# A change to a kernel

A Trainium2 kernel in raw Bass. Each change is traced through the code before it is run; then its result is given, and at the end why.

## The inputs

The reference program's inputs, by name, type and shape:

~~~text
x: float32 [6250, 128]
src: int32 [106250]
dst: int32 [106250]
edge_type_4: int32 [106250]
edge_weight: float32 [106250]
L0_gnn_W: float32 [128, 128]
L0_gnn_b: float32 [128]
L1_gnn_W1: float32 [4, 256, 128]
L1_gnn_b1: float32 [4, 128]
L1_gnn_W2: float32 [4, 128, 128]
L1_gnn_b2: float32 [4, 128]
L1_gnn_W_ih: float32 [384, 128]
L1_gnn_W_hh: float32 [384, 128]
L1_gnn_b_ih: float32 [384]
L1_gnn_b_hh: float32 [384]
~~~

## The kernel

This version passes the check below. Parts that the changes do not touch are left out, as marked.

~~~python
from contextlib import ExitStack
import numpy as np
import concourse.bass as bass
from concourse import mybir
from concourse.alu_op_type import AluOpType as ALU
F32 = mybir.dt.float32
BF16 = mybir.dt.bfloat16
I32 = mybir.dt.int32
ACT = mybir.ActivationFunctionType
AX = mybir.AxisListType.X
P = 128
WIN = 32
GT = 4
PR = 2
GP = GT // PR
NG = 4
UT = GT * NG
CW = 125
LAG = 3
FAR = 1.0e6
EPS = 1e-5
MAGIC = 12582912.0
def gnn_program(nc, x, src, dst, etype, eweight, W0, b0, W1, b1, W2, b2, Wih, Whh, bih, bhh, out):
    N, D = x.shape
    E = src.shape[0]
    T = W1.shape[0]
    KEYS = WIN * T
    NCH = N // CW
    NTILE = -(-E // P)
    NB = -(-NTILE // UT)
    NT = NB * UT
    NBLK = 4
    PB = NT // PR // NBLK
    NCOL = NT + UT
    NW = -(-N // WIN)
    NPAD = NW * WIN
    LASTB = NPAD - WIN
    PIECES = ((0, 16), (16, 32), (32, NCH))
    NPC = len(PIECES)
    assert NBLK * PB * PR == NT and PB <= P
    assert D == P and KEYS == P and NCH * CW == N and CW <= P
    h0_tab = nc.dram_tensor("h0_tab", [N, D], F32).ap()
# ... lines 43 to 49 left out
    q_rows = q_tab.rearrange("n (t d) -> (n t) d", t=T)
    with ExitStack() as ctx:
        def sb(name, shape, dt=F32):
# ... lines 53 to 59 stand in the diff
        A0 = 2 * NPAD
        def tmp(n, dt=F32):
            t = accs[0:PB, A0 + n * ECOL:A0 + (n + 1) * ECOL]
# ... lines 63 to 65 left out
        dst_i, src_i, typ_i = tmp(0, I32), tmp(1, I32), tmp(2, I32)
        w_a, src_a, typ_a, rel_a, key_a, src4_a, cap_a = (tmp(n) for n in range(3, 10))
        HT = 3
        edge0 = sb("edge0", [P, 3 * NT])
        rel_t, typ_t, w_t = (edge0[:, k * NT:(k + 1) * NT] for k in range(3))
# ... lines 71 to 75 left out
        base_i = sb("base_i", [PB, NBLK + 1], I32)
        oct_f = sb("oct_f", [PB, 4])
        tile_no = sb("tile_no", [PB, NBLK])
# ... lines 79 to 85 stand in the diff
        b0bc = sb("b0bc", [P, D])
        nought = sb("nought", [P, 1])
        flag_i = sb("flag_i", [1, 1], I32)
        ident = sb("ident", [P, P])
        ones = sb("ones", [P, P])
        iota = sb("iota", [P, KEYS])
        w0t = sb("w0t", [P, D])
# ... lines 93 to 101 left out
        G = sb("G", [P, NG, GT, D])
# ... lines 103 to 118 left out
        st = sb("st", [P, 3, T * D])
        h1b = sb("h1b", [P, 3, CW])
        h1s = h1b[:, 0, :]
        g_more = sb("g_more", [P, 2, GT, D])
# ... lines 123 to 128 left out
        LIN = NCH * D
        x_rows = accs[0:CW, 0:LIN].rearrange("p (c d) -> p c d", d=D)
        TG = [(c, min(4, NCH - c)) for c in range(0, NCH, 4)]
# ... lines 132 to 135 left out
        x_lin = x.rearrange("(p c) d -> p c d", p=CW)
        h0_lin = h0_tab.rearrange("(p c) d -> p c d", p=CW)
        x_mod = x.rearrange("(c p) d -> p c d", p=CW)
        HALVES = (slice(0, 112), slice(112, CW))
        cntb = sb("cntb", [T + 1, 2, CW])
# ... lines 141 to 154 stand in the diff
            return accs[:, F0 + k * TO * FW:F0 + (k + 1) * TO * FW].rearrange("p (t f) -> p t f", f=FW)
        def ones_of(k):
            return accs[:, k * TO * CW:(k + 1) * TO * CW].rearrange("p (t n) -> p t n", n=CW)
# ... lines 158 to 167 stand in the diff
        def q_st(k):
            return (st[0:CW, 2, :], hot_st[:, 1, :])[k]
# ... lines 170 to 178 left out
        pb = [ctx.enter_context(nc.psum_tensor(f"bank{i}", [P, 512], F32)) for i in range(8)]
        s = {n: sem("s_" + n) for n in (
            "dst_in src_in typ_in w_in w0_in w0_set bias_in wload w12_in pads const qpad zero wT sets "
            "step scan flagsum oct rows_out masks prep baseout basein "
            "rel_go pstep floats rel_in keys_in key16_in key_st preT preC wrap x_again "
            "stats0 sqrt0 norm0_a norm0_d norm0_p zeroed xs_pad tab tab_t tab_c tab_m tab_e "
# ... lines 185 to 196 stand in the diff
        class Steps:
            def __init__(self, key, names, ahead=1):
                self.sem, self.names, self.m, self.ahead = s[key], names.split(), len(names.split()), ahead
            def start(self, eng):
                eng.sem_inc(self.sem, self.ahead * self.m)
            def at(self, name, c, back=0):
                return c * self.m + ((self.ahead - back) * self.m + self.names.index(name) + 1)
            def wait(self, eng, name, c, back=0):
                eng.wait_ge(self.sem, self.at(name, c, back))
            def done(self, ins):
                ins.then_inc(self.sem, 1)
        MD = Steps("mid_d", "x1 stats mean eps inv twice half rstd h q")
        MA = Steps("mid_a", "sums cnt x1 sqrt hT p zero")
        MP = Steps("mid_p", "agg hT p q")
        UD = Steps("upd_d", "rh pre diff zdiff new out")
        UA = Steps("upd_a", "agg r z n")
        UP = Steps("upd_p", "agg gates outT")
# ... lines 214 to 221 left out
        def bcast(ap, n):
            return ap.unsqueeze(2).to_broadcast([ap.shape[0], ap.shape[1], n])
        def mid(ap, n):
            return ap.unsqueeze(1).to_broadcast([ap.shape[0], n, ap.shape[1]])
        def load_edges(eng, ap, to, pads, ev):
            flat = to.rearrange("p g e -> p (g e)")
            eng.dma_start(flat[0:LR, :], ap[0:LR * OCT].rearrange("(p e) -> p e", e=OCT)).then_inc(s[ev], 16)
            eng.wait_ge(s["pads"], pads)
# ... lines 230 to 236 stand in the diff
        WLOADS = 4 * 16
# ... lines 238 to 253 stand in the diff
            eng.dma_start(b2s[:, :], b2).then_inc(s["w12_in"], 16)
            eng.wait_ge(s["prep"], 5)
            with nc.allow_non_contiguous_dma(reason="one column of 104 numbers"):
                eng.dma_start(base_tab[0:NT // PR].rearrange("(p g) -> p g", p=PB), base_i[:, 0:NBLK]).then_inc(s["baseout"], 16)
                eng.dma_start(base_tab[NT // PR:].rearrange("(p a) -> p a", a=1), base_i[:, NBLK:]).then_inc(s["baseout"], 16)
            eng.wait_ge(s["baseout"], 32)
            eng.dma_start(base_row[:, :], base_tab.rearrange("(a n) -> a n", a=1)).then_inc(s["basein"], 16)
            eng.wait_ge(s["qpad"], 1)
# ... lines 262 to 267 stand in the diff
            eng.dma_start(b1r[:, :], b1.rearrange("(a t) d -> a (t d)", a=1).to_broadcast([P, T * D])).then_inc(s["bias_in"], 16)
            eng.wait_ge(s["const"], 5)
# ... lines 270 to 284 left out
        def act_turned(eng, ks):
            for k in ks:
                n = TG[k][1]
                eng.wait_ge(s["tab_t"], k + 1)
                if k >= 4:
                    eng.wait_ge(s["tab_m"], k - 3)
                eng.activation(hot_rows[:, k % 4, 0:n * CW], pb[k % 2][:, 0:n * CW], ACT.Relu).then_inc(s["tab_c"], 1)
# ... lines 292 to 294 left out
        def act_root(eng, b):
            cols = slice(*PIECES[b])
            eng.wait_ge(s["stats0"], 3 * b + 1)
            eng.activation(sd0[:, cols], var0[:, cols], ACT.Sqrt).then_inc(s["sqrt0"], 1)
        def act_edges(eng, arrays):
            for n in arrays:
                to = (src_t, typ_t, rel_t, w_t, src4_t, key_t)[n]
                eng.wait_ge(s["preT"], n + 1)
                b = EDGE_BANK[n]
                half = NT // 2
                HK = NBLK * PR // 2
                for k in range(2):
                    ins = eng.activation(
                        to[:, 0:NT].rearrange("e (p k) -> e k p", k=2 * HK)[:, k * HK:(k + 1) * HK, :],
                        pb[b + k][:, 0:half].rearrange("e (k p) -> e k p", k=HK), ACT.Copy)
                ins.then_inc(s["preC"], 1)
# ... lines 311 to 321 left out
        def pe_table(eng):
            def turn(k):
                c, n = TG[k]
                i = next(i for i, (a, b) in enumerate(PIECES) if a <= c < b)
                for q in ("norm0_a", "norm0_d", "norm0_p"):
                    eng.wait_ge(s[q], i + 1)
                if k >= 2:
                    eng.wait_ge(s["tab_c"], k - 1)
                for j in range(n):
                    ins = eng.transpose(pb[k % 2][:, j * CW:(j + 1) * CW], x_rows[:, c + j, :], ident[0:CW, 0:CW])
                ins.then_inc(s["tab_t"], 1)
            def times_w0(k):
                eng.wait_ge(s["tab_c"], k + 1)
                if k >= 2:
                    eng.wait_ge(s["tab_e"], k - 1)
                for j in range(TG[k][1]):
                    ins = eng.matmul(pb[2 + k % 2][0:CW, j * D:(j + 1) * D], hot_rows[:, k % 4, j * CW:(j + 1) * CW], w0t[:, :],
# ... lines 339 to 344 stand in the diff
                if k:
# ... lines 346 to 364 stand in the diff
                b = EDGE_BANK[n]
                for k in range(NBLK * PR):
                    c = k * PB % (NT // 2)
                    ins = eng.transpose(pb[b + 2 * k // (NBLK * PR)][:, c:c + PB],
                                        a[:, k // PR, k % PR * P:(k % PR + 1) * P], ident[0:PB, 0:PB])
                ins.then_inc(s["preT"], 1)
        def pool_prologue(eng):
            eng.memset(ones[:, :], 1.0).then_inc(s["const"], 1)
            eng.wait_ge(s["const"], 1)
            eng.affine_select(out=ident[:, :], in_=ones[:, :], compare_op=ALU.is_equal, fill=0.0, base=0,
                              pattern=[[-1, P]], channel_multiplier=1).then_inc(s["const"], 1)
            eng.iota(iota[:, :], [[1, KEYS]], base=0, channel_multiplier=0,
                     allow_small_or_imprecise_dtypes=True).then_inc(s["const"], 1)
            eng.iota(part[:, :], [[0, 1]], base=0, channel_multiplier=1, allow_small_or_imprecise_dtypes=True)
            eng.iota(tile_no[:, :], [[PR, NBLK]], base=0, channel_multiplier=PR * NBLK,
                     allow_small_or_imprecise_dtypes=True).then_inc(s["const"], 1)
# ... lines 381 to 389 stand in the diff
            ins.then_inc(s["step"], 1)
            eng.wait_ge(s["step"], in_order[0])
        def dve_pads(eng):
            eng.memset(dst_i[LR:PB, :, :], int(FAR)).then_inc(s["pads"], 1)
            eng.memset(src_i[LR:PB, :, :], 0).then_inc(s["pads"], 1)
            eng.memset(typ_i[LR:PB, :, :], 0).then_inc(s["pads"], 1)
            eng.memset(w_a[LR:PB, :, :], 0.0).then_inc(s["pads"], 1)
        def dve_scan(eng):
            eng.wait_ge(s["const"], 4)
            eng.wait_ge(s["dst_in"], EDGES_IN)
# ... lines 400 to 407 left out
            eng.tensor_tensor(bad[:, 0, :], base_f[:, :], late[:, :], ALU.is_lt)
            eng.tensor_tensor(bad[:, 1, :], low[:, :], base_f[:, :], ALU.is_lt)
            eng.tensor_scalar(bad[:, 3, :], top[:, :], oct_f[:, 0:1], float(CW) - 0.5, ALU.subtract, ALU.is_gt)
# ... lines 411 to 416 stand in the diff
        def dve_octets(eng):
            seq(eng, eng.tensor_scalar(oct_f[:, 2:3], oct_f[:, 1:2], float(CW), None, ALU.mult))
            seq(eng, eng.tensor_tensor(oct_f[:, 3:4], oct_f[:, 0:1], oct_f[:, 2:3], ALU.subtract))
            eng.tensor_scalar(oct_d[:, :], ident[0:PB, 0:PB], oct_f[:, 3:4], None, ALU.mult).then_inc(s["oct"], 1)
        def dve_flag(eng):
            eng.wait_ge(s["flagsum"], 1)
            seq(eng, eng.tensor_scalar(badp[:, 0:1], pb[4][:, 0:1], 0.5, None, ALU.is_gt))
            eng.tensor_copy(flag_i[:, :], badp[0:1, 0:1]).then_inc(s["prep"], 1)
            eng.tensor_scalar(badp[:, 1:2], badp[:, 0:1], -1.0, 1.0, ALU.mult, ALU.add).then_inc(s["prep"], 1)
            eng.wait_ge(s["prep"], 2)
            eng.tensor_scalar(base_f[:, :], base_f[:, :], badp[0:PB, 1:2], None, ALU.mult).then_inc(s["prep"], 1)
            seq(eng, eng.tensor_scalar(oct_f[:, 1:3], oct_f[:, 1:3], badp[0:PB, 1:2], None, ALU.mult))
            eng.tensor_copy(base_i[:, NBLK:NBLK + 1], oct_f[:, 1:2]).then_inc(s["prep"], 1)
            eng.wait_ge(s["prep"], 3)
            eng.tensor_copy(base_i[:, 0:NBLK], base_f[:, :]).then_inc(s["prep"], 1)
            eng.tensor_scalar(oct_f[:, 3:4], badp[0:PB, 1:2], float(CW), None, ALU.mult).then_inc(s["rel_go"], 1)
        def dve_masks(eng):
# ... lines 434 to 449 stand in the diff
            eng.wait_ge(s["floats"], 2)
            eng.scalar_tensor_tensor(src4_a, src_a, float(T), typ_a, ALU.mult, ALU.add).then_inc(s["keys_in"], 1)
            seq(eng, eng.tensor_tensor(cap_a, dst_i, bcast(base_f[:, :], PR * P), ALU.subtract))
            eng.scalar_tensor_tensor(key_a, cap_a, float(T), typ_a, ALU.mult, ALU.add).then_inc(s["keys_in"], 1)
            eng.scalar_tensor_tensor(key16.rearrange("p (g e) -> p g e", g=NBLK), cap_a, float(T), typ_a,
                                     ALU.mult, ALU.add).then_inc(s["key16_in"], 1)
        def dve_gate_bias(eng):
            eng.wait_ge(s["sets"], 1)
# ... lines 458 to 484 left out
        def dve_stats(eng, b):
            eng.wait_ge(s_x[b], 32)
            for c in range(*PIECES[b]):
                ins = eng.bn_stats(xstats[:, c, :], x_rows[:, c, :])
            seq(eng, ins)
        def dve_variance(eng, b):
            cols = slice(*PIECES[b])
            sh, va, r = shift0[:, cols], var0[:, cols], rs0[:, cols]
            mean_e, m2_e, mean_o, m2_o = (xstats[:, cols, i] for i in (1, 2, 4, 5))
            eng.tensor_tensor(sh, mean_e, mean_o, ALU.add)
            eng.tensor_tensor(va, m2_e, m2_o, ALU.add)
            seq(eng, eng.tensor_tensor(r, mean_e, mean_o, ALU.subtract))
            seq(eng, eng.scalar_tensor_tensor(r, r, 0.25, r, ALU.mult, ALU.mult))
            seq(eng, eng.scalar_tensor_tensor(va, va, 1.0 / D, r, ALU.mult, ALU.add))
            eng.tensor_scalar(va, va, EPS, None, ALU.add).then_inc(s["stats0"], 1)
        def dve_scales(eng, b):
            cols = slice(*PIECES[b])
            sh, va, r, q = shift0[:, cols], var0[:, cols], rs0[:, cols], sd0[:, cols]
            eng.wait_ge(s["sqrt0"], b + 1)
            seq(eng, eng.reciprocal(r, q))
            seq(eng, eng.tensor_tensor(r, r, va, ALU.mult))
            seq(eng, eng.tensor_tensor(q, r, q, ALU.add))
            seq(eng, eng.reciprocal(r, q))
            eng.scalar_tensor_tensor(sh, sh, -1.0, r, ALU.mult, ALU.mult).then_inc(s["stats0"], 1)
            eng.tensor_scalar(q, r, 2.0, None, ALU.mult).then_inc(s["stats0"], 1)
        def act_normalize(eng, b):
            eng.wait_ge(s["stats0"], 3 * b + 3)
            for c in shares(b)[0]:
                ins = eng.activation(x_rows[:, c, :], x_rows[:, c, :], ACT.Relu, bias=shift0[:, c:c + 1], scale=sd0[:, c:c + 1])
            ins.then_inc(s["norm0_a"], 1)
# ... lines 515 to 520 left out
        def dve_normalize(eng, b):
            scaled(eng, b, shares(b)[1]).then_inc(s["norm0_d"], 1)
        def pool_normalize(eng, b):
            scaled(eng, b, shares(b)[2]).then_inc(s["norm0_p"], 1)
        def dve_table(eng, ks):
            eng.wait_ge(s["bias_in"], 32)
            for k in ks:
                n = TG[k][1]
# ... lines 529 to 534 stand in the diff
            for k, (c, n) in enumerate(TG):
                eng.wait_ge(s["tab_e"], k + 1)
                for h in HALVES:
                    eng.dma_start(h0_lin[h, c:c + n, :], table_rows(k)[h]).then_inc(s["tab"], 16)
        X_AGAIN = 2 * NPC * 16
        def layer(eng, step, chunk, sweep_start=None, sweep_end=None):
# ... lines 541 to 566 left out
        def pairs_in(eng, key, g, back=0, p=0):
            eng.wait_ge(s[key], g.pair + (RING * GP - back * GP + p))
        def bases(eng, pair, many, top=LASTB):
# ... lines 570 to 580 left out
        def l0_pool(eng):
# ... lines 582 to 599 left out
        def l0_dve(eng):
            eng.sem_inc(s["hot0"], RING)
            eng.sem_inc(s["acc0"], RING * GP)
# ... lines 603 to 607 left out
            def hots(g):
                cols = bass.ds(g.col, GT)
# ... lines 610 to 631 left out
                    eng.tensor_tensor(a, o[0:T + 1, 256 + p * WIN:256 + (p + 1) * WIN], a, ALU.add).then_inc(s["acc0"], 1)
# ... lines 633 to 654 left out
        def l0_act(eng):
# ... lines 656 to 660 left out
            def chunk(c, pairs, k):
                cols = bass.ds(c * CW, CW)
# ... lines 663 to 684 left out
        def l0_pe(eng):
# ... lines 686 to 725 left out
        def l0_sp(eng):
# ... lines 727 to 743 left out
        def l1_pool(eng):
# ... lines 745 to 764 left out
        def l1_sp(eng):
# ... lines 766 to 789 left out
        def l1_dve(eng):
# ... lines 791 to 849 left out
        def l1_act(eng):
# ... lines 851 to 886 left out
        def l1_pe(eng):
# ... lines 888 to 952 left out
        def ready(c):
            return NG * (c + LAG)
        def chunk_at(g, after):
# ... lines 956 to 997 stand in the diff
                    ins = eng.bn_stats(stats2[0:CW, k, :], xs[0:CW, 2 * p + k, 0:D])
                seq(eng, ins)
# ... lines 1000 to 1002 left out
                eng.tensor_scalar(var2, var2, EPS, None, ALU.add).then_inc(s["c_var"], 1)
            def normalize(p):
# ... lines 1005 to 1015 left out
                ins.then_inc(s["c_nrm"], 1)
            def q_out(p):
                eng.wait_ge(s["c_q"], p + 1)
                eng.wait_ge(s["st_q"], p * 32 + 16)
                for k in range(2):
                    ins = eng.tensor_tensor(q_st(k), pb[PQ_BANK[k]][0:CW, :], b1r[0:CW, :], ALU.add)
                ins.then_inc(s["c_qe"], 1)
            def gather_sums(o, b):
# ... lines 1024 to 1061 stand in the diff
            def hidden(p):
                eng.wait_ge(s["c_hT"], p + 1)
# ... lines 1064 to 1072 stand in the diff
                if p == 0:
                    eng.wait_ge(s["key_st"], 16)
                part_c = accs[:, Z0 + p * ZW:min(Z0 + (p + 1) * ZW, NPAD * T)]
                eng.activation(part_c, nought[:, :].to_broadcast([P, part_c.shape[1]]), ACT.Copy)
                for k in range(2):
                    ins = eng.activation(p_st(k), pb[PQ_BANK[k]][0:CW, :], ACT.Copy)
# ... lines 1079 to 1100 stand in the diff
                if o >= 4:
                    eng.wait_ge(s["acc0"], o - 3)
                for t in range(TO):
# ... lines 1104 to 1117 stand in the diff
                if before is not None:
                    eng.wait_ge(s[before[0]], before[1])
                for k in range(2):
                    ins = eng.matmul(pb[PQ_BANK[k]][0:CW, :], h1_pair[:, k * CW:(k + 1) * CW],
                                     weights[:, :, :].rearrange("f t g -> f (t g)"), start=True, stop=True)
                ins.then_inc(s[done], 1)
# ... lines 1124 to 1129 stand in the diff
                    rows_of(p, w1b, ("c_pe", p + 1), "c_q")
                if (p := pair_at(o, P_P)) is not None:
                    rows_of(p, w1a, ("c_qe", p) if p else None, "c_p")
# ... lines 1133 to 1141 stand in the diff
                    c = 2 * p + k
                    eng.dma_start(p_tab[c * CW:(c + 1) * CW, :], p_st(k)).then_inc(s["st_p"], 16)
                eng.wait_ge(s["c_qe"], p + 1)
                for k in range(2):
                    c = 2 * p + k
                    eng.dma_start(q_tab[c * CW:(c + 1) * CW, :], q_st(k)).then_inc(s["st_q"], 16)
        def f1_pool(eng):
            eng.wait_ge(s["out0"], NOCT)
            eng.wait_ge(s["preC"], 5)
            eng.wait_ge(s["st_p"], ALL_STORED)
# ... lines 1152 to 1158 left out
        def f1_sp(eng):
# ... lines 1160 to 1185 left out
            def finished(c):
                eng.wait_ge(s["u_add"], c + 1)
                eng.dma_start(out[c * CW:(c + 1) * CW, :], o_st[0:CW, :]).then_inc(s["upd_st"], 16)
            for g in range(-2, STEPS1):
# ... lines 1190 to 1196 left out
                    node_rows(c)
                if (c := chunk_at(g, U_ST)) is not None:
# ... lines 1199 to 1205 stand in the diff
            def hots(g):
                if g >= NG:
# ... lines 1208 to 1213 left out
                eng.tensor_scalar(hotT[:, g % HT, :], key_rows[o % 2][:, half * GT * P:(half + 1) * GT * P], part[:, :], None,
                                  ALU.is_equal).then_inc(s["hot1"], 1)
# ... lines 1216 to 1223 left out
            def candidate(c):
# ... lines 1225 to 1228 left out
                eng.tensor_tensor(d, pb[7][:, 0:CW], d, ALU.add).then_inc(s["u_pre"], 1)
            def blend(c):
# ... lines 1231 to 1233 left out
                eng.tensor_tensor(d, d, n_, ALU.add).then_inc(s["u_new"], 1)
            def add_x(c):
                eng.wait_ge(s["u_out"], c + 1)
                eng.wait_ge(s["upd_st"], c * 16 + 16)
# ... lines 1238 to 1244 stand in the diff
                eng.wait_ge(s["out1"], g + 1)
                for p in range(GP):
# ... lines 1247 to 1249 left out
                    eng.tensor_tensor(a, pb[4 + g % 2][:, p * KEYS:(p + 1) * KEYS], a, ALU.add).then_inc(s["acc1"], 1)
# ... lines 1251 to 1264 left out
        def f1_act(eng):
# ... lines 1266 to 1294 left out
        def f1_pe(eng):
# ... lines 1296 to 1337 left out
            def turned(c):
                eng.wait_ge(s["u_new"], c + 1)
                if c:
                    eng.wait_ge(s["u_add"], c)
                eng.transpose(pb[0][0:CW, 0:D], d, ident[:, :]).then_inc(s["u_out"], 1)
# ... lines 1343 to 1353 left out
        def choose(eng, general, fast):
            eng.wait_ge(s["prep"], 1)
            flag = nc.values_load(flag_i[0:1, 0:1], engines=[eng.engine], min_val=0, max_val=1)
            with eng.If(flag):
                for f in general:
                    f(eng)
            with eng.Else():
                for f in fast:
                    f(eng)
        block = ctx.enter_context(nc.Block())
# ... lines 1364 to 1405 stand in the diff
            dve_scan(eng)
# ... lines 1407 to 1438 stand in the diff
    import concourse.bacc as bacc
    from concourse.bass_utils import run_bass_kernel_spmd
# ... lines 1441 to 1450 left out
~~~

## The check

Each version is built for the chip and then run in the instruction-level simulator with its race detector on. The run must end, and the outputs must be finite and agree with the reference within bounds. A version can fail by a data race, a semaphore race, a deadlock, NaN or inf, wrong values, a read of memory that it has not written, or a refusal by the build. The simulator fills memory that was never written with NaN and refuses most reads of bytes that still belong to an earlier tile.

## Change 1, to the kernel above

~~~diff
--- before.py
+++ after.py
@@ -53,7 +53,7 @@
             return ctx.enter_context(nc.sbuf_tensor(name, shape, dt))
         def sem(name):
             return ctx.enter_context(nc.semaphore(name))
-        xs = sb("xs", [P, NCH + 1, D + T])
+        xs = sb("xs", [P, NCH + 1, D + T + 1])
         accs = sb("accs", [P, NPAD * T])
         acc0 = accs[:, 0:NPAD]
         cnt = accs[0:T + 1, NPAD:2 * NPAD]
@@ -79,7 +79,7 @@
         late = sb("late", [PB, NBLK])
         top = sb("top", [PB, NBLK])
         low = sb("low", [PB, NBLK])
-        bad = sb("bad", [PB, 5, NBLK])
+        bad = sb("bad", [PB, 6, NBLK])
         badp = sb("badp", [P, 2])
         tiny = sb("tiny", [P, 2])
         part = sb("part", [P, 1])
@@ -141,14 +141,14 @@
         g_cnt = cntb[:, 0, :]
         NGRP = NT // GT
         R0, R1 = 6, 10
-        FW = D + T
+        FW = D + T + 1
         HR = 4
         TO = NBLK * PR
         NPAIR = NCH // 2
         NOCT = NT // (NBLK * PR)
-        F0 = LIN
+        F0 = HR * TO * CW
         Z0 = F0 + R0 * TO * FW
-        assert NOCT == PB and Z0 <= NPAD * T and TO == 2 * GT and NCH == 2 * NPAIR and F0 + (len(TG) - 1) * 4 * D <= A0 and HR * TO * CW <= LIN
+        assert NOCT == PB and Z0 <= A0 and TO == 2 * GT and NCH == 2 * NPAIR and LIN + (len(TG) - 1) * 4 * D <= A0
         from_t = nodehot[0:CW, :, :, :].rearrange("p a b n -> p (a b n)")[:, 0:NOCT]
         next_t = nodehot[0:CW, :, :, :].rearrange("p a b n -> p (a b n)")[:, NOCT:2 * NOCT]
         def slot0(k):
@@ -158,10 +158,17 @@
         K16 = A0 + 10 * ECOL
         key16 = accs[0:PB, K16:K16 + ECOL // 2].bitcast(BF16)
         key_rows = [a[:, :, :, :].rearrange("p a b n -> p (a b n)").bitcast(BF16) for a in (nodew, nodehot)]
-        stats2 = sb("stats2", [P, 2, 6])
-        rs2 = sb("rs2", [P, 2])
         h1_pair = h1b[:, 0:2, :].rearrange("p a n -> p (a n)")
-        cnt_pair = cntb[0:T, :, :].rearrange("p a n -> p (a n)")
+        cnt_pair = cntb[0:T + 1, :, :].rearrange("p a n -> p (a n)")
+        free0 = G[:, :, :, :].rearrange("p a t d -> p (a t d)")
+        sT = free0[:, 0:2 * CW]
+        x_in = [free0[0:CW, (k + 1) * 2 * D:(k + 2) * 2 * D].rearrange("p (c d) -> p c d", c=2) for k in range(2)]
+        est = [free0[:, 6 * D + k * TO * 6:6 * D + (k + 1) * TO * 6].rearrange("p (t k) -> p t k", k=6) for k in range(2)]
+        e_shift, e_var, e_r, e_root, e_scale = ([free0[:, 7 * D + (2 * i + k) * TO:7 * D + (2 * i + k + 1) * TO]
+                                                 for k in range(2)] for i in range(5))
+        stats2 = free0[:, 8 * D:8 * D + 12].rearrange("p (c k) -> p c k", k=6)
+        rs2 = free0[:, 8 * D + 12:8 * D + 14]
+        b0_row = g_more[0:T + 1, 0, 0, :]
         hot_st = hot[0:CW, :, :, :].rearrange("p a b k -> p a (b k)")
         def p_st(k):
             return (st[0:CW, 1, :], hot_st[:, 0, :])[k]
@@ -185,12 +192,13 @@
             "idx0 dv0 hot0 out0 acc0 "
             "idx1 hot1 tr1 tc1 exp1 sum1 relu1 out1 acc1 "
             "swept0 swept1 shift "
-            "mid_d mid_a mid_p st_c st_h st_p st_q upd_d upd_a upd_p upd_ld upd_st "
+            "e_var e_root e_scale b0_set b0_in c_tr c_sT c_w0 c_x1 mid_d mid_a mid_p st_c st_h st_p st_q upd_d upd_a upd_p upd_ld upd_st "
             "iota_set c_var c_sqrt c_nrm c_hT c_h1 c_p c_pe c_q c_qe "
             "u_agg u_aggc u_gate u_rz u_pre u_tanh u_new u_out u_add").split()}
         s_x = [sem(f"s_x{i}") for i in range(NPC)]
         s_g0 = [sem(f"s_gather0_{q}") for q in range(R0)]
         s_g1 = [sem(f"s_gather1_{q}") for q in range(R1)]
+        s_xl = [sem(f"s_xrows{q}") for q in range(2)]
         s_k = [sem(f"s_keys{q}") for q in range(2)]
         s_ld = [sem(f"s_ld{q}") for q in range(3)]
         s_q = [sem(f"s_qwin{q}") for q in range(NG)]
@@ -230,7 +238,7 @@
             eng.dma_start(flat[LR:n_full, :], ap[LR * OCT:n_full * OCT].rearrange("(p e) -> p e", e=OCT)).then_inc(s[ev], 16)
             eng.dma_start(flat[n_full:PB, 0:n_tail], ap[E - n_tail:E].rearrange("(a e) -> a e", a=1)).then_inc(s[ev], 16)
         EDGES_IN = 3 * 16
-        EDGE_BANK = (4, 6, 4, 6, 4, 6)
+        EDGE_BANK = (6, 4, 6, 4, 6, 4)
         iota_p = pb[1][:, 0:P]
         SUM_BANK = (0, 2, 3, 6)
         PQ_BANK = (5, 7)
@@ -238,16 +246,11 @@
         W12_IN = 4 * 16
         def sp_prologue(eng):
             load_edges(eng, dst, dst_i, 1, "dst_in")
-            for i, (a, b) in enumerate(PIECES):
-                if i == 1:
-                    load_edges(eng, src, src_i, 2, "src_in")
-                for h in HALVES:
-                    eng.dma_start(x_rows[h, a:b, :], x_lin[h, a:b, :]).then_inc(s_x[i], 16)
+            load_edges(eng, src, src_i, 2, "src_in")
+            load_edges(eng, eweight, w_a, 4, "w_in")
             load_edges(eng, etype, typ_i, 3, "typ_in")
-            load_edges(eng, eweight, w_a, 4, "w_in")
-            for a, b in PIECES:
-                for h in HALVES:
-                    eng.dma_start(xs[h, a:b, 0:D], x_mod[h, a:b, :]).then_inc(s["x_again"], 16)
+            eng.wait_ge(s["b0_set"], 1)
+            eng.dma_start(b0_row[T:T + 1, :], b0.rearrange("(a d) -> a d", a=1)).then_inc(s["b0_in"], 16)
             for to, ap in ((w1a, W1[:, 0:D, :].rearrange("t f g -> f t g")), (w1b, W1[:, D:2 * D, :].rearrange("t f g -> f t g")),
                            (w2, W2.rearrange("t f g -> f t g"))):
                 eng.dma_start(to[:, :, :], ap).then_inc(s["w12_in"], 16)
@@ -262,6 +265,14 @@
             eng.dma_start(q_tab[N:NPAD, :], zrows[0:NPAD - N, :]).then_inc(s["st_q"], 16)
             for k in ("st_c", "st_h", "st_p", "upd_st"):
                 eng.sem_inc(s[k], 16)
+        def sp_x(eng):
+            for i, (a, b) in enumerate(PIECES):
+                for h in HALVES:
+                    eng.dma_start(x_rows[h, a:b, :], x_lin[h, a:b, :]).then_inc(s_x[i], 16)
+            eng.wait_ge(s["xs_pad"], 1)
+            for a, b in PIECES:
+                for h in HALVES:
+                    eng.dma_start(xs[h, a:b, 0:D], x_mod[h, a:b, :]).then_inc(s["x_again"], 16)
         def act_prologue(eng):
             eng.dma_start(w_raw[:, 0, :], W0).then_inc(s["w0_in"], 16)
             eng.dma_start(b0bc[:, :], b0.rearrange("(a d) -> a d", a=1).to_broadcast([P, D])).then_inc(s["bias_in"], 16)
@@ -339,6 +350,7 @@
                                      start=True, stop=True)
                 ins.then_inc(s["tab_m"], 1)
             eng.wait_ge(s["w0_set"], 1)
+            eng.wait_ge(s["sets"], 1)
             for k in range(len(TG) + 1):
                 if k < len(TG):
                     turn(k)
@@ -346,19 +358,16 @@
                     times_w0(k - 1)
         def pe_weights(eng):
             eng.wait_ge(s["wload"], WLOADS)
-            eng.wait_ge(s["tab_c"], len(TG))
-            eng.wait_ge(s["tab_e"], len(TG))
             for k in range(3):
                 eng.transpose(pb[0][:, k * D:(k + 1) * D], w_raw[:, 1 + k, :], ident[:, :])
             for k in range(3):
                 eng.transpose(pb[3][:, k * D:(k + 1) * D], w_raw[:, 4 + k, :], ident[:, :])
             eng.transpose(pb[3][:, 384:390], bg_raw, ident[0:6, 0:6]).then_inc(s["wT"], 1)
         def pe_edges(eng, arrays):
-            eng.wait_ge(s["prep"], 1)
             for n, (a, k, v) in list(enumerate(((src_a, "floats", 1), (typ_a, "floats", 2), (rel_a, "rel_in", 1),
                                            (w_a, "w_in", EDGES_IN), (src4_a, "keys_in", 1), (key_a, "keys_in", 2))))[arrays]:
                 eng.wait_ge(s[k], v)
-                if n == 0:
+                if n == 1:
                     eng.wait_ge(s["masks"], 1)
                 if n >= 2:
                     eng.wait_ge(s["preC"], n - 1)
@@ -381,9 +390,9 @@
             eng.memset(nought[:, :], 0.0)
             eng.memset(tiny[:, 0:1], 1.0).then_inc(s["const"], 1)
             eng.memset(zrows, 0.0).then_inc(s["qpad"], 1)
-        def pool_edges(eng):
-            eng.memset(xs[:, :, D:D + T], 0.0)
-            eng.memset(xs[:, NCH, 0:D], 0.0).then_inc(s["xs_pad"], 1)
+            eng.memset(b0_row, 0.0).then_inc(s["b0_set"], 1)
+        def pool_sums(eng):
+            eng.memset(xs[:, :, :], 0.0).then_inc(s["xs_pad"], 1)
         in_order = [0]
         def seq(eng, ins):
             in_order[0] += 1
@@ -411,6 +420,9 @@
             eng.tensor_scalar(bad[:, 4, :], low[:, :], oct_f[:, 0:1], None, ALU.is_lt)
             eng.tensor_scalar(oct_f[:, 1:2], oct_f[:, 1:2], MAGIC, None, ALU.add)
             seq(eng, eng.tensor_tensor(top[:, :], top[:, :], base_f[:, :], ALU.subtract))
+            eng.wait_ge(s["w_in"], EDGES_IN)
+            seq(eng, eng.tensor_reduce(late[:, :], w_a, AX, ALU.min))
+            eng.tensor_scalar(bad[:, 5, :], late[:, :], 0.0, None, ALU.is_lt)
             eng.tensor_scalar(oct_f[:, 1:2], oct_f[:, 1:2], -MAGIC, None, ALU.add)
             seq(eng, eng.tensor_scalar(bad[:, 2, :], top[:, :], float(WIN) - 0.5, None, ALU.is_gt))
             eng.tensor_reduce(badp[0:PB, 0:1], bad[:, :, :], mybir.AxisListType.XY, ALU.max).then_inc(s["scan"], 1)
@@ -434,16 +446,11 @@
             eng.wait_ge(s["rows_out"], 1)
             eng.tensor_scalar(from_t, pb[5][0:CW, 0:PB], part[0:CW, :], None, ALU.is_le)
             eng.tensor_scalar(next_t, pb[5][0:CW, 0:PB], part[0:CW, :], None, ALU.is_gt).then_inc(s["masks"], 1)
-        pool_order = [0]
-        def pool_seq(eng, ins):
-            pool_order[0] += 1
-            ins.then_inc(s["pstep"], 1)
-            eng.wait_ge(s["pstep"], pool_order[0])
-        def pool_rel(eng):
+        def dve_rel(eng):
             eng.wait_ge(s["rel_go"], 1)
             dst_o, rel_o, key_o = (a.rearrange("p g e -> p (g e)") for a in (dst_i, rel_a, key_a))
-            pool_seq(eng, eng.tensor_scalar(rel_o, dst_o, oct_f[:, 2:3], None, ALU.subtract))
-            pool_seq(eng, eng.tensor_scalar(key_o, rel_o, float(CW) - 0.5, oct_f[:, 3:4], ALU.is_gt, ALU.mult))
+            seq(eng, eng.tensor_scalar(rel_o, dst_o, oct_f[:, 2:3], None, ALU.subtract))
+            seq(eng, eng.tensor_scalar(key_o, rel_o, float(CW) - 0.5, oct_f[:, 3:4], ALU.is_gt, ALU.mult))
             eng.tensor_tensor(rel_o, rel_o, key_o, ALU.subtract).then_inc(s["rel_in"], 1)
         def dve_keys(eng):
             eng.wait_ge(s["rel_in"], 1)
@@ -529,6 +536,37 @@
                 eng.wait_ge(s["tab_m"], k + 1)
                 eng.tensor_tensor(table_rows(k), pb[2 + k % 2][0:CW, 0:n * D].rearrange("p (c d) -> p c d", d=D),
                                   mid(b0bc[0:CW, :], n), ALU.add).then_inc(s["tab_e"], 1)
+        def act_h0(eng):
+            act_root(eng, 0)
+            act_normalize(eng, 0)
+            act_root(eng, 1)
+            act_turned(eng, range(0, 2))
+            act_normalize(eng, 1)
+            act_turned(eng, range(2, 4))
+            act_root(eng, 2)
+            act_turned(eng, range(4, 6))
+            act_normalize(eng, 2)
+            act_turned(eng, range(6, len(TG)))
+        def dve_h0(eng):
+            before = in_order[0]
+            dve_stats(eng, 0)
+            dve_variance(eng, 0)
+            dve_stats(eng, 1)
+            dve_scales(eng, 0)
+            dve_normalize(eng, 0)
+            dve_variance(eng, 1)
+            dve_stats(eng, 2)
+            dve_scales(eng, 1)
+            dve_normalize(eng, 1)
+            dve_variance(eng, 2)
+            dve_table(eng, range(0, 2))
+            dve_scales(eng, 2)
+            dve_normalize(eng, 2)
+            dve_table(eng, range(2, len(TG)))
+            in_order[0] = before
+        def pool_h0(eng):
+            for b in range(NPC):
+                pool_normalize(eng, b)
         def h0_stored(eng):
             eng.wait_ge(s["tab"], 32 * len(TG))
         def sp_store_h0(eng):
@@ -956,42 +994,70 @@
             c, r = divmod(g - after, NG)
             c -= LAG
             return c if r == 0 and 0 <= c < NCH else None
-        STEPS0 = NOCT + 6
+        STEPS0 = NOCT + 7
         STEPS1 = NGRP + 12
         U_AGG, U_AGGC, U_GATE, U_RZ, U_PRE, U_TANH, U_NEW, U_OUT, U_ADD, U_ST = 1, 1, 3, 3, 5, 5, 7, 8, 9, 11
         SEEN0, WEIGHED0 = 3, 1
-        D_VAR, D_ROOT, D_NRM, P_TURN, A_HID, P_P, A_P, P_Q, D_Q = 0, 0, 1, 1, 2, 3, 3, 4, 5
+        P_SUMS, A_SUMS, P_W0, D_X1, A_ROOT, D_NRM, P_TURN, A_HID, P_P, A_P, P_Q, D_Q = 0, 0, 1, 1, 1, 2, 2, 2, 3, 3, 4, 5
         def pair_at(o, after):
             c, r = divmod(o - after - 2 * (LAG + 1), 4)
             return c if r == 0 and 0 <= c < NPAIR else None
         def f0_pool(eng):
-            h0_stored(eng)
-            eng.wait_ge(s["preT"], 6)
             eng.wait_ge(s["preC"], 1)
             for o in range(NOCT):
                 if o >= R0:
                     eng.wait_ge(s["out0"], o - R0 + 1)
                 for t in range(TO):
                     k = o * TO + t
-                    eng.indirect_dma_start(slot0(o % R0)[:, t, 0:D], None, h0_tab,
+                    eng.indirect_dma_start(slot0(o % R0)[:, t, 0:D], None, x,
                                            bass.IndirectOffsetOnAxis(src_t[:, k:k + 1], 0)).then_inc(s_g0[o % R0], 16)
         def f0_dve(eng):
             eng.wait_ge(s["preC"], 4)
-            eng.wait_ge(s["tab_c"], len(TG))
             eng.wait_ge(s["xs_pad"], 1)
             eng.tensor_copy(iota_p, iota[:, :]).then_inc(s["iota_set"], 1)
             eng.wait_ge(s["iota_set"], 1)
-            h0_stored(eng)
+            eng.wait_ge(s["bias_in"], 32)
             var2, sq2, r2 = mv2[0:CW, :, 1], sd2[0:CW, :], rs2[0:CW, :]
             def hots(o):
                 cols, G0 = slice(o * TO, (o + 1) * TO), slot0(o % R0)
                 if o >= HR:
                     eng.wait_ge(s["out0"], o - HR + 1)
-                eng.tensor_tensor(G0[:, :, D:FW], mid(iota_p[:, 0:T], TO), bcast(typ_t[:, cols], T), ALU.is_equal)
+                eng.tensor_copy(G0[:, :, D + T:FW], w_t[:, cols].unsqueeze(2))
+                eng.tensor_tensor(G0[:, :, D:D + T], mid(iota_p[:, 0:T], TO), bcast(typ_t[:, cols], T), ALU.is_equal)
                 eng.tensor_tensor(ones_of(o % HR), mid(iota_p[:, 0:CW], TO), bcast(rel_t[:, cols], CW),
                                   ALU.is_equal).then_inc(s["hot0"], 1)
+            def edge_stats(o):
+                b = o % 2
+                sh, va, r = e_shift[b], e_var[b], e_r[b]
+                eng.wait_ge(s_g0[o % R0], 16 * TO * (o // R0 + 1))
+                if o >= 2:
+                    eng.wait_ge(s["dv0"], o - 1)
+                for t in range(TO):
+                    ins = eng.bn_stats(est[b][:, t, :], slot0(o % R0)[:, t, 0:D])
+                seq(eng, ins)
+                mean_e, m2_e, mean_o, m2_o = (est[b][:, :, i] for i in (1, 2, 4, 5))
+                eng.tensor_tensor(sh, mean_e, mean_o, ALU.add)
+                eng.scalar_tensor_tensor(va, m2_e, EPS * D, m2_o, ALU.add, ALU.add)
+                seq(eng, eng.tensor_tensor(r, mean_e, mean_o, ALU.subtract))
+                seq(eng, eng.scalar_tensor_tensor(r, r, 0.25, r, ALU.mult, ALU.mult))
+                eng.scalar_tensor_tensor(va, va, 1.0 / D, r, ALU.mult, ALU.add).then_inc(s["e_var"], 1)
+            def edge_scales(o):
+                b = o % 2
+                sh, va, r, q, sc = e_shift[b], e_var[b], e_r[b], e_root[b], e_scale[b]
+                eng.wait_ge(s["e_root"], o + 1)
+                seq(eng, eng.tensor_tensor(r, q, q, ALU.mult))
+                seq(eng, eng.tensor_tensor(r, r, va, ALU.add))
+                seq(eng, eng.reciprocal(r, r))
+                seq(eng, eng.tensor_tensor(r, r, q, ALU.mult))
+                seq(eng, eng.scalar_tensor_tensor(sc, r, 2.0, w_t[:, o * TO:(o + 1) * TO], ALU.mult, ALU.mult))
+                eng.scalar_tensor_tensor(sh, sh, -0.5, sc, ALU.mult, ALU.mult).then_inc(s["e_scale"], 1)
+            def x1_rows(p):
+                eng.wait_ge(s["c_w0"], p + 1)
+                eng.wait_ge(s_xl[p % 2], 16 * (p // 2 + 1))
+                eng.tensor_tensor(xs[0:CW, 2 * p:2 * p + 2, 0:D], pb[1][0:CW, P:P + 2 * D].rearrange("p (c d) -> p c d", c=2),
+                                  x_in[p % 2], ALU.add).then_inc(s["c_x1"], 1)
             def variance(p):
-                eng.wait_ge(s["acc0"], 4 * p + 2 * (LAG + 1))
+                eng.wait_ge(s["c_x1"], p + 1)
                 if p:
                     eng.wait_ge(s["c_nrm"], p)
                 for k in range(2):
@@ -1024,38 +1090,50 @@
                 eng.wait_ge(s["out0"], o + 1)
                 if o:
                     eng.wait_ge(s["acc0"], o)
-                else:
-                    eng.wait_ge(s["x_again"], X_AGAIN)
                 got = pb[SUM_BANK[o % 4]][0:CW, 0:FW]
                 for n, m in ((0, from_t), (1, next_t)):
                     a = xs[0:CW, bass.ds(b + n, 1), :].rearrange("p a f -> p (a f)")
                     ins = eng.scalar_tensor_tensor(a, got, m[:, o:o + 1], a, ALU.mult, ALU.add)
                 ins.then_inc(s["acc0"], 1)
             for o in range(-SEEN0, STEPS0):
+                if 0 <= o + WEIGHED0 < NOCT:
+                    edge_stats(o + WEIGHED0)
                 if o + SEEN0 < NOCT:
                     hots(o + SEEN0)
+                if 0 <= o + WEIGHED0 < NOCT:
+                    edge_scales(o + WEIGHED0)
                 if (p := pair_at(o, D_NRM)) is not None:
                     normalize(p)
                 if 1 <= o <= NOCT:
                     if (o - 1) % 4 == 0:
                         first = bases(eng, NT // PR + o - 1, 4, NCH - 1)
                     gather_sums(o - 1, first[(o - 1) % 4])
-                if (p := pair_at(o, D_VAR)) is not None:
+                if (p := pair_at(o, D_X1)) is not None:
+                    x1_rows(p)
                     variance(p)
                 if (p := pair_at(o, D_Q)) is not None:
                     q_out(p)
         def f0_act(eng):
-            h0_stored(eng)
             eng.wait_ge(s["preT"], 6)
             ZW = -(-(NPAD * T - Z0) // NPAIR)
             def zero(ap):
                 eng.activation(ap, nought[0:ap.shape[0], :].to_broadcast([ap.shape[0], ap.shape[1]]), ACT.Copy).then_inc(s["zeroed"], 1)
+            def edge_root(o):
+                eng.wait_ge(s["e_var"], o + 1)
+                eng.activation(e_root[o % 2], e_var[o % 2], ACT.Sqrt).then_inc(s["e_root"], 1)
             def weigh(o):
-                G0 = slot0(o % R0)
-                eng.wait_ge(s_g0[o % R0], 16 * TO * (o // R0 + 1))
+                G0, sh, sc = slot0(o % R0), e_shift[o % 2], e_scale[o % 2]
+                eng.wait_ge(s["e_scale"], o + 1)
                 for t in range(TO):
-                    ins = eng.activation(G0[:, t, 0:D], G0[:, t, 0:D], ACT.Copy, scale=w_t[:, o * TO + t:o * TO + t + 1])
+                    ins = eng.activation(G0[:, t, 0:D], G0[:, t, 0:D], ACT.Relu, bias=sh[:, t:t + 1], scale=sc[:, t:t + 1])
                 ins.then_inc(s["dv0"], 1)
+            def sums_out(p):
+                eng.wait_ge(s["c_tr"], p + 1)
+                if p:
+                    eng.wait_ge(s["c_w0"], p)
+                eng.wait_ge(s["st_c"], p * 16 + 16)
+                eng.activation(sT, pb[4][:, 0:2 * CW], ACT.Copy)
+                eng.activation(cnt_pair, pb[4][0:T + 1, 256:256 + 2 * CW], ACT.Copy).then_inc(s["c_sT"], 1)
             def root(p):
                 eng.wait_ge(s["c_var"], p + 1)
                 eng.activation(sd2[0:CW, :], mv2[0:CW, :, 1], ACT.Sqrt).then_inc(s["c_sqrt"], 1)
@@ -1064,9 +1142,7 @@
                 if p:
                     eng.wait_ge(s["c_q"], p)
                 eng.wait_ge(s["st_h"], p * 16 + 16)
-                eng.wait_ge(s["st_c"], p * 16 + 16)
-                eng.activation(h1_pair, pb[4][:, 0:2 * CW], ACT.Relu, scale=2.0)
-                eng.activation(cnt_pair, pb[4][0:T, 256:256 + 2 * CW], ACT.Copy).then_inc(s["c_h1"], 1)
+                eng.activation(h1_pair, pb[4][:, 0:2 * CW], ACT.Relu, scale=2.0).then_inc(s["c_h1"], 1)
             def p_out(p):
                 eng.wait_ge(s["c_p"], p + 1)
                 eng.wait_ge(s["st_p"], p * 32 + 16)
@@ -1079,22 +1155,25 @@
                 ins.then_inc(s["c_pe"], 1)
             for o in range(-WEIGHED0, STEPS0):
                 if o + WEIGHED0 < NOCT:
+                    edge_root(o + WEIGHED0)
                     weigh(o + WEIGHED0)
+                if (p := pair_at(o, A_SUMS)) is not None:
+                    sums_out(p)
                 if (p := pair_at(o, A_HID)) is not None:
                     hidden(p)
-                if (p := pair_at(o, D_ROOT)) is not None:
+                if (p := pair_at(o, A_ROOT)) is not None:
                     root(p)
                 if (p := pair_at(o, A_P)) is not None:
                     p_out(p)
-                if o == 0:
-                    zero(accs[:, HR * TO * CW:LIN])
             eng.wait_ge(s["out0"], NOCT)
-            zero(accs[:, 0:HR * TO * CW])
+            zero(accs[:, 0:F0])
             zero(accs[:, F0:Z0])
         def f0_pe(eng):
             eng.wait_ge(s["preC"], 6)
             eng.wait_ge(s["sets"], 1)
             eng.wait_ge(s["w12_in"], W12_IN)
+            eng.wait_ge(s["w0_set"], 1)
+            eng.wait_ge(s["b0_in"], 16)
             def octet(o):
                 eng.wait_ge(s["hot0"], o + 1)
                 eng.wait_ge(s["dv0"], o + 1)
@@ -1104,14 +1183,30 @@
                     ins = eng.matmul(pb[SUM_BANK[o % 4]][0:CW, 0:FW], ones_of(o % HR)[:, t, :], slot0(o % R0)[:, t, :],
                                      start=t == 0, stop=t == TO - 1)
                 ins.then_inc(s["out0"], 1)
+            def sums_turned(p):
+                eng.wait_ge(s["acc0"], 4 * p + 2 * (LAG + 1))
+                if p:
+                    eng.wait_ge(s["c_sT"], p)
+                    eng.wait_ge(s["c_h1"], p)
+                for k in range(2):
+                    eng.transpose(pb[4][:, k * CW:(k + 1) * CW], xs[0:CW, 2 * p + k, 0:D], ident[0:CW, 0:CW])
+                for k in range(2):
+                    ins = eng.transpose(pb[4][0:T + 1, 256 + k * CW:256 + (k + 1) * CW], xs[0:CW, 2 * p + k, D:FW], ident[0:CW, 0:CW])
+                ins.then_inc(s["c_tr"], 1)
+            def times_w0(p):
+                eng.wait_ge(s["c_sT"], p + 1)
+                if p:
+                    eng.wait_ge(s["c_x1"], p)
+                for k in range(2):
+                    o = pb[1][0:CW, P + k * D:P + (k + 1) * D]
+                    eng.matmul(o, sT[:, k * CW:(k + 1) * CW], w0t[:, :], start=True, stop=False)
+                    ins = eng.matmul(o, cntb[0:T + 1, k, :], b0_row, start=False, stop=True)
+                ins.then_inc(s["c_w0"], 1)
             def turned(p):
                 eng.wait_ge(s["c_nrm"], p + 1)
-                if p:
-                    eng.wait_ge(s["c_h1"], p)
+                eng.wait_ge(s["c_sT"], p + 1)
                 for k in range(2):
-                    eng.transpose(pb[4][:, k * CW:(k + 1) * CW], st[0:CW, 0, k * D:(k + 1) * D], ident[0:CW, 0:CW])
-                for k in range(2):
-                    ins = eng.transpose(pb[4][0:T, 256 + k * CW:256 + (k + 1) * CW], xs[0:CW, 2 * p + k, D:FW], ident[0:CW, 0:CW])
+                    ins = eng.transpose(pb[4][:, k * CW:(k + 1) * CW], st[0:CW, 0, k * D:(k + 1) * D], ident[0:CW, 0:CW])
                 ins.then_inc(s["c_hT"], 1)
             def rows_of(p, weights, before, done):
                 eng.wait_ge(s["c_h1"], p + 1)
@@ -1124,6 +1219,10 @@
             for o in range(STEPS0):
                 if o < NOCT:
                     octet(o)
+                if (p := pair_at(o, P_SUMS)) is not None:
+                    sums_turned(p)
+                if (p := pair_at(o, P_W0)) is not None:
+                    times_w0(p)
                 if (p := pair_at(o, P_TURN)) is not None:
                     turned(p)
                 if (p := pair_at(o, P_Q)) is not None:
@@ -1133,9 +1232,17 @@
         def f0_sp(eng):
             c_rows = c_tab.rearrange("(c t) n -> t c n", t=T)
             h_rows = h_tab.rearrange("(c f) n -> f c n", f=P)
+            def x_rows_of(p):
+                eng.dma_start(x_in[p % 2], x_mod[:, 2 * p:2 * p + 2, :]).then_inc(s_xl[p % 2], 16)
+            x_rows_of(0)
+            x_rows_of(1)
             for p in range(NPAIR):
+                eng.wait_ge(s["c_sT"], p + 1)
+                eng.dma_start(c_rows[:, 2 * p:2 * p + 2, :], cntb[0:T, :, :]).then_inc(s["st_c"], 16)
+                if p + 2 < NPAIR:
+                    eng.wait_ge(s["c_x1"], p + 1)
+                    x_rows_of(p + 2)
                 eng.wait_ge(s["c_h1"], p + 1)
-                eng.dma_start(c_rows[:, 2 * p:2 * p + 2, :], cntb[0:T, :, :]).then_inc(s["st_c"], 16)
                 eng.dma_start(h_rows[:, 2 * p:2 * p + 2, :], h1b[:, 0:2, :]).then_inc(s["st_h"], 16)
                 eng.wait_ge(s["c_pe"], p + 1)
                 for k in range(2):
@@ -1199,7 +1306,6 @@
                     finished(c)
             eng.wait_ge(s["upd_st"], 16 * NCH + 16)
         def f1_dve(eng):
-            h0_stored(eng)
             dve_gate_bias(eng)
             for k in ("st_p", "st_q"):
                 eng.wait_ge(s[k], ALL_STORED)
@@ -1238,7 +1344,7 @@
                 eng.tensor_tensor(o_st[0:CW, :], pb[0][0:CW, 0:D], xs[0:CW, c, 0:D], ALU.add).then_inc(s["u_add"], 1)
             def add_up(g):
                 if g == 0:
-                    eng.wait_ge(s["zeroed"], 3)
+                    eng.wait_ge(s["zeroed"], 2)
                     eng.wait_ge(s["c_pe"], NPAIR)
                 if g % NG == 0:
                     base[:] = bases(eng, g * GP, NG * GP)
@@ -1364,42 +1470,31 @@
         @block.sync
         def _(eng):
             sp_prologue(eng)
-            sp_store_h0(eng)
             eng.wait_ge(s["key16_in"], 1)
             eng.dma_start(key_tab.rearrange("(p e) -> p e", p=PB), key16).then_inc(s["key_st"], 16)
-            choose(eng, [l0_sp, l1_sp], [f0_sp, f1_sp])
+            choose(eng, [sp_x, sp_store_h0, l0_sp, l1_sp], [f0_sp, f1_sp])
         @block.scalar
         def _(eng):
             act_prologue(eng)
             act_float(eng, "src_in", src_a, src_i)
+            act_edges(eng, range(1))
             act_w0(eng)
-            act_root(eng, 0)
-            act_edges(eng, range(1))
-            act_normalize(eng, 0)
-            act_root(eng, 1)
-            act_turned(eng, range(0, 2))
-            act_normalize(eng, 1)
-            act_turned(eng, range(2, 4))
-            act_root(eng, 2)
-            act_turned(eng, range(4, 6))
-            act_normalize(eng, 2)
-            act_turned(eng, range(6, len(TG)))
             act_float(eng, "typ_in", typ_a, typ_i)
             act_edges(eng, range(1, 4))
             act_weights(eng)
             act_edges(eng, range(4, 6))
             act_wrap(eng, src_t, 1)
             act_wrap(eng, src4_t, 5)
-            choose(eng, [l0_act, l1_act], [f0_act, f1_act])
+            choose(eng, [act_h0, l0_act, l1_act], [f0_act, f1_act])
         @block.tensor
         def _(eng):
+            eng.wait_ge(s["const"], 3)
+            pe_edges(eng, slice(0, 1))
             pe_prologue(eng)
-            pe_edges(eng, slice(0, 1))
-            pe_table(eng)
             pe_edges(eng, slice(1, 4))
             pe_weights(eng)
             pe_edges(eng, slice(4, 6))
-            choose(eng, [l0_pe, l1_pe], [f0_pe, f1_pe])
+            choose(eng, [pe_table, l0_pe, l1_pe], [f0_pe, f1_pe])
         @block.vector
         def _(eng):
             dve_pads(eng)
@@ -1407,32 +1502,15 @@
             dve_octets(eng)
             dve_flag(eng)
             dve_masks(eng)
-            dve_stats(eng, 0)
-            dve_variance(eng, 0)
-            dve_stats(eng, 1)
-            dve_scales(eng, 0)
-            dve_normalize(eng, 0)
-            dve_variance(eng, 1)
-            dve_stats(eng, 2)
-            dve_scales(eng, 1)
-            dve_normalize(eng, 1)
-            dve_variance(eng, 2)
-            dve_table(eng, range(0, 2))
-            dve_scales(eng, 2)
-            dve_normalize(eng, 2)
-            dve_table(eng, range(2, len(TG)))
+            dve_rel(eng)
             dve_keys(eng)
             eng.wait_ge(s["basein"], 16)
-            choose(eng, [l0_dve, l1_dve], [f0_dve, f1_dve])
+            choose(eng, [dve_h0, l0_dve, l1_dve], [f0_dve, f1_dve])
         @block.gpsimd
         def _(eng):
             pool_prologue(eng)
-            pool_edges(eng)
-            pool_rel(eng)
-            pool_normalize(eng, 0)
-            pool_normalize(eng, 1)
-            pool_normalize(eng, 2)
-            choose(eng, [l0_pool, l1_pool], [f0_pool, f1_pool])
+            pool_sums(eng)
+            choose(eng, [pool_h0, l0_pool, l1_pool], [f0_pool, f1_pool])
 _INS = ["x", "src", "dst", "edge_type_4", "edge_weight", "L0_gnn_W", "L0_gnn_b", "L1_gnn_W1", "L1_gnn_b1", "L1_gnn_W2",
         "L1_gnn_b2", "L1_gnn_W_ih", "L1_gnn_W_hh", "L1_gnn_b_ih", "L1_gnn_b_hh"]
 def kernel(**inputs):
~~~

### Trace

1. The hunks in diff order.
 - `xs` is one column wider per row. `bad` goes from 5 to 6 planes. `FW = D + T + 1`, `F0 = HR * TO * CW`, and the assert changes.
 - `stats2` and `rs2` move into `G` as `free0`, joined by `sT`, `x_in`, `est` and `e_*`. `b0_row` lies in `g_more`. `cnt_pair` has T+1 rows.
 - New semaphores are `e_*`, `b0_*`, `c_tr`, `c_sT`, `c_w0`, `c_x1` and `s_xl`.
 - `EDGE_BANK` is swapped. SP loads are reordered and the x loads move to `sp_x`.
 - The PE drops its `tab_*` and `prep` waits. Pool zeroes all of `xs`.
 - `dve_scan` tests the weights' sign. `pool_rel` becomes `dve_rel`. The h0 work moves into the general branch.
 - The fast path gathers `x`, normalizes per edge, sums, turns in bank 4, multiplies by W0 in bank 1, and adds x.
 - `zeroed` is awaited at 2. The engine blocks are reordered.

2. Sizes. The comment "one column of 104 numbers" gives PB = NOCT = 104, so NT = 832. KEYS = 128 gives T = 4. With N = 6250, NCH = 50, NPAIR = 25, NPAD = 6272 and A0 = 12544. Then LIN = 6400, and 6400 + 12·512 = 12544 ≤ A0 meets the assert exactly. FW = 133, F0 = 4000, and Z0 = 4000 + 6·8·133 = 10384 ≤ 12544. `ones_of` fills 0..4000 and the slots 4000..10384, clear of the edge temporaries from A0. Dropping the `preT` wait in `f0_pool` therefore closes. The growth of `xs` is 204 bytes per partition, which is small.

3. `free0` ranges: `sT` 0..250, `x_in` 256..768, `est` 768..864, `e_*` 896..976, `stats2` and `rs2` 1024..1038, all within the 2048 of `G`. Whether some prologue buffer (`w_raw`, for instance) is a view of `G`, or `zrows` of `g_more`, stands in omitted lines and is left open.

4. Prologue order. Does `b0_row` get both its zeros and its bias in order? Pool's memset increments `b0_set`, SP waits for it and loads row 4, and `f0_pe` waits `b0_in` 16. That closes. Array n=0 now goes to banks 6 and 7 before the flag work in banks 4 and 5. n=1 goes to 4 and 5 after `masks`, and n≥2 waits `preC` n−1. The PE waits `const` 3, so `ident` exists.

5. `dve_scan`: `late` is read into `bad[:,0]`, then rewritten by the reduce behind a `seq`, and `bad[:,5]` follows another `seq`. `w_in` needs pad 4, and `dve_pads` runs first. `dve_h0` restores `in_order`, so the fast branch counts from the right value.

6. Arithmetic. `va` becomes (m2e + m2o + D·eps)/D + 0.25·diff². r = q/(q²+va) = 1/(2q), the scale is w/q, and the shift is −mean·w/q. With w ≥ 0, enforced by the flag, Relu commutes with the weight. The sixth column group sums w, so `sT`·W0 plus `cntb` row 4 times b0 gives the weighted sum of h0. Rows 0..3 of `b0_row` are zero. `x1_rows` adds x. Values agree.

7. Loop by hand for p=0. At o=8 DVE does `edge_scales(9)`, which waits `e_root` 10. ACT posts that first in its o=8, before `sums_out(0)`. DVE's `gather_sums(7)` brings `acc0` to 8, PE `sums_turned(0)` follows, ACT copies, and `c_sT` becomes 1. At o=9 PE `octet(9)` needs `dv0` 10, from ACT's `weigh(9)` at o=8 ahead of `sums_out`. Then `times_w0(0)` runs, and DVE `x1_rows(0)` waits `c_w0` 1.
 - Middle, p=12: the same at o=56 and 57, with `acc0` 56.
 - Last, p=24: `acc0` needs 4·24+8 = 104 = NOCT, supplied at o=104. `q_out` falls at o=109 < 111. No deadlock.

8. Reuse. `est` and `e_shift` for o wait `dv0` o−1, so `weigh(o−2)` is done. `sT` and `cntb` wait `c_w0` p and `st_c` 16p+16. `x_in[p%2]` is reloaded after `c_x1` p+1. Bank 4 is rewritten by `sums_turned` after `c_sT` p and `c_h1` p, and by `turned` after `c_sT` p+1. Each closes. `zero` is now called twice, matching `zeroed` 2.

9. Bank 1. `iota_p = pb[1][:, 0:P]` is read by every `hots`, through `mid(iota_p[:, 0:T], TO)` and `mid(iota_p[:, 0:CW], TO)`, on partitions 0..127. The new `times_w0` writes `pb[1][0:CW, P + k * D:P + (k + 1) * D]`, columns 128..384. The bank holds 512 fp32, so it is the same bank and the same quadrants, with different bytes. Is a PE write ordered against the DVE reads?
 - `times_w0(p)` waits `c_sT` p+1 and, for p>0, `c_x1` p. It stands behind `octet(4p+9)`, which waits `hot0` 4p+10 and `dv0` 4p+10.
 - DVE runs `hots(o + SEEN0)` three octets ahead. In iteration 9 it runs `hots(12)` after `edge_stats(10)`, with no wait on `c_w0` before it. That wait comes only in `x1_rows(0)`, at the end of the iteration. `hots(12)` waits `out0` 9, which does not include `times_w0(0)`.
 - So `hots(12)` can run before, during or after `times_w0(0)`. In time, `acc0` 8 ends DVE's iteration 8. PE then does four transposes, ACT two copies, and PE four matmuls, while DVE does eight `bn_stats`, short operations and then the large `ones_of` compare of 1000 elements per partition. The windows are of like length, and the pattern repeats 25 times.

10. Does disjointness of columns help? No. The Trainium skill's PSUM page says that two engines on one bank and quadrant at once raise a collision even for disjoint columns, and that colliding reads return wrong data. The hardware does not arbitrate. In the code before, bank 1 held only `iota_p` in the fast loop, after `iota_set`, so nothing else touched it there. `start=True` clearing the bits leaves the iota data intact, so values alone would not show it.

11. Weighing. Waits, counts, arithmetic and lifetimes close in the printed lines. The remaining fault is the unordered PE write to bank 1 beside DVE's `iota_p` reads, a PSUM bank conflict that the race detector should meet at pair 0. Some doubt remains over whether the detector judges by bank or by bytes; by bytes the version would probably run through. The forecast is a data race.

Verdict before the run: it fails with a data race (chance of passing: 36 in 100).

### Result

The version failed with a data race.

~~~text
PsumBankConflict: PSUM bank conflict (core 0): DVE READ(bank1) and the earlier PE WRITE(bank1) both use PSUM bank 1, partitions 0-31, and nothing orders them: the earlier instruction is PE instruction #145 and engine DVE is only synchronized with PE instructions through #130.
Prior Instruction I-8893 :  PE Matmult out=[dt.float32@bank1_set+256:[[512, 125], [1, 128]]] in=[dt.float32@w0t_set:[[128, 128], [1, 128]], dt.float32@G_set+125:[[2048, 128], [1, 125]]] start_tensor_calc=True stop_tensor_calc=False tile_size=(128, 128) tile_position=(0, 0) 
Current Instruction I-15688 : DVE TensorTensor out=[dt.float32@accs_set+4128:[[25088, 128], [133, 8], [1, 4]]] in=[dt.float32@bank1_set:[[512, 128], [0, 8], [1, 4]], dt.float32@edge0_set+928:[[2496, 128], [1, 8], [0, 4]]] op=AluOpType.is_equal 
~~~

## Trying a fix

Step 9 found this fault. PE #145 is `times_w0(0)`'s first matmul for k=1, writing bank 1 from column 256; the DVE read is `hots(12)`'s type compare (`edge0_set+928`, column 96), synchronized only through PE #130. Reading `iota` from SBUF in both compares removes the shared bank.

~~~diff
--- before.py
+++ after.py
@@ -1024,6 +1024,6 @@
                     eng.wait_ge(s["out0"], o - HR + 1)
                 eng.tensor_copy(G0[:, :, D + T:FW], w_t[:, cols].unsqueeze(2))
-                eng.tensor_tensor(G0[:, :, D:D + T], mid(iota_p[:, 0:T], TO), bcast(typ_t[:, cols], T), ALU.is_equal)
-                eng.tensor_tensor(ones_of(o % HR), mid(iota_p[:, 0:CW], TO), bcast(rel_t[:, cols], CW),
+                eng.tensor_tensor(G0[:, :, D:D + T], mid(iota[:, 0:T], TO), bcast(typ_t[:, cols], T), ALU.is_equal)
+                eng.tensor_tensor(ones_of(o % HR), mid(iota[:, 0:CW], TO), bcast(rel_t[:, cols], CW),
                                   ALU.is_equal).then_inc(s["hot0"], 1)
             def edge_stats(o):
~~~

`iota` holds the values copied into `iota_p`, and `dve_scan` has waited for it, so `hots` stays correct without touching bank 1. The copy stays for a likely later user; `c_sT` orders it before the first matmul. `x1_rows` and `times_w0` are ordered by `c_w0` and `c_x1`. No count or space changes. The remaining risk is a second conflict, or a lifetime in `G` resting on left-out lines, that this early stop hid. Chance of passing: 73 in 100.

The patched version passed the check.

The pass confirms that with `iota` read from SBUF no access in the run conflicts on bank 1; the patched version was not run on a chip. This cures the fault and adds no wait. It gives up reading the constant from PSUM in `hots`. The copy into `iota_p` now has no printed reader in `f0_dve`; that a later part uses it was a guess at left-out lines. The two edited compares were not tested separately.

## Why change 1 failed

The deciding rule, from the PSUM skill page and the message, is that two engines conflict by bank and 32-partition quadrant, even at disjoint columns. Before the change no printed line of the fast loop wrote bank 1, so the reads there needed no wait against the PE. A chip has the same unordered pair: the page says an overlap raises `PSUM_COLLISION` and gives wrong reads.

The trace in hindsight. The forecast was right, and step 9 decided it: same pair of accesses, `hots(12)` against `times_w0(0)`.

Step 9 is false in "the pattern repeats 25 times". `hots(4p + 12)` is issued only while 4p + 12 < 104, so p runs 0 to 22, which is 23 times. Its "stands behind `octet(4p+9)`" fails at p = 24, where `octet(105)` is never called, and its timing leaves out the eight matmuls of `octet(9)` that PE issues between the four transposes and `times_w0(0)`.

Step 6 is false in "The sixth column group sums w". The weight is the single column D + T = 132, the third group after D features and T types.

The result settles the doubt of step 11: disjoint bytes do not clear a pair, and the message names bank and partitions. The row lengths 25088, 2496 and 2048 in it confirm NPAD, NT and the size of `G`. Step 3 left aliases of `G` and `g_more` open on omitted lines. The pass of the patched version shows no fault from them in that run.

To carry over. When a change puts a matmul output into spare columns of a PSUM bank, list every other engine's reads and writes of that bank in the quadrants that the output touches, reads of constants included, and find the wait or chain of waits that orders each one against the matmul.
